# A change to a kernel

A Trainium2 kernel in raw Bass. Each change is traced through the code before it is run; then its result is given, and at the end why.

## The inputs

From the reference program:

~~~python
kernel_name = 'mk_prb_d1_jaxref_r4_9d34b8'
_drawn_inputs = setup_inputs
def setup_inputs(seed: int=0):
    np.random.seed(seed)
    _w = jnp.asarray
    def _L0_attn_setup():
        import jax, jax.numpy as jnp
        import numpy as np
        B, L, C, H, W = (4, 1024, 256, 16, 128)
        D = C // H
        STRIDE = W // 2
        def _local_attention(x, w_qkv, b_qkv, w_out, b_out):
            b, l, c = x.shape
            pad = -l % W
            x = jnp.pad(x, ((0, 0), (0, pad), (0, 0)))
            lp = l + pad
            qkv = (x @ w_qkv + b_qkv).reshape(b, lp, 3, H, D).transpose(2, 0, 3, 1, 4)
            q, k, v = (qkv[0], qkv[1], qkv[2])
            nw = (lp - W) // STRIDE + 1
            idx = jnp.arange(nw)[:, None] * STRIDE + jnp.arange(W)[None, :]
            qw = q[:, :, idx, :]
            kw = k[:, :, idx, :]
            vw = v[:, :, idx, :]
            scores = jnp.einsum('bhnqd,bhnkd->bhnqk', qw, kw) / jnp.sqrt(jnp.float32(D))
            probs = jax.nn.softmax(scores, axis=-1)
            ow = jnp.einsum('bhnqk,bhnkd->bhnqd', probs, vw)
            o = ow.transpose(0, 2, 3, 1, 4).reshape(b, nw * W, c)
            o = o @ w_out + b_out
            return o[:, :l, :]
        key = jax.random.key(seed)
        k0, k1, k2 = jax.random.split(key, 3)
        s = 0.02
        return {'x': jax.random.normal(k0, (B, L, C), jnp.float32), 'w_qkv': jax.random.normal(k1, (C, 3 * C), jnp.float32) * s, 'b_qkv': jnp.zeros((3 * C,), jnp.float32), 'w_out': jax.random.normal(k2, (C, C), jnp.float32) * s, 'b_out': jnp.zeros((C,), jnp.float32)}
    _L0_attn_in = _L0_attn_setup()
    def _L0_ffn_setup():
        import jax, jax.numpy as jnp
        import numpy as np
        TOP_K = 2
        key = jax.random.key(seed)
        k1, k2, k3, k4 = jax.random.split(key, 4)
        B, T, D, H, E = (2, 512, 256, 512, 8)
        x = jax.random.normal(k1, (B, T, D), dtype=jnp.float32)
        w12 = jax.random.normal(k2, (E, 2 * H, D), dtype=jnp.float32) * D ** (-0.5)
        w3 = jax.random.normal(k3, (E, D, H), dtype=jnp.float32) * H ** (-0.5)
        gate_w = jax.random.normal(k4, (E, D), dtype=jnp.float32) * D ** (-0.5)
        return {'x': x, 'w12': w12, 'w3': w3, 'gate_w': gate_w}
    _L0_ffn_in = _L0_ffn_setup()
    _d = {'L0_attn_x': _L0_attn_in['x'], 'L0_attn_w_qkv': _L0_attn_in['w_qkv'], 'L0_attn_b_qkv': _L0_attn_in['b_qkv'], 'L0_attn_w_out': _L0_attn_in['w_out'], 'L0_attn_b_out': _L0_attn_in['b_out'], 'L0_ffn_w12': _L0_ffn_in['w12'], 'L0_ffn_w3': _L0_ffn_in['w3'], 'L0_ffn_gate_w': _L0_ffn_in['gate_w']}
    _x0 = _d['L0_attn_x']
    _d['L0_attn_x'] = jax.random.normal(jax.random.fold_in(jax.random.key(seed), 1), (8, 512, 256), dtype=_x0.dtype)
    del _x0
    return _d
def setup_inputs(seed=0):
    import zlib
    import numpy as np
    out = dict(_drawn_inputs(seed))
    spreads = {'L0_attn_b_qkv': (0.0, 0.285), 'L0_attn_b_out': (0.0, 0.1)}
    factors = {'L0_attn_w_qkv': 7.014}
    for name, (base, spread) in spreads.items():
        noise = np.random.default_rng([zlib.crc32(name.encode()), seed]).standard_normal(out[name].shape)
        drawn = base * np.exp(spread * noise) if base else spread * noise
        out[name] = jnp.asarray(drawn.astype(out[name].dtype))
    for name, factor in factors.items():
        out[name] = (out[name] * factor).astype(out[name].dtype)
    return out
~~~

## The kernel

This version passes the check below. Parts that the changes do not touch are left out, as marked.

~~~python
from contextlib import ExitStack
import concourse.bass as bass
from concourse import mybir
F32 = mybir.dt.float32
BF16 = mybir.dt.bfloat16
F32R = mybir.dt.float32r
I32 = mybir.dt.int32
U32 = mybir.dt.uint32
ALU = mybir.AluOpType
ACT = mybir.ActivationFunctionType
AX_X = mybir.AxisListType.X
AX_XY = mybir.AxisListType.XY
P = 128
B, L, D = 8, 512, 256
NC_D = D // P
TB = L // P
NT = B * TB
H, HD = 16, 16
WIN, STRIDE = 128, 64
NWIN = L // WIN
SPAN = STRIDE * (NWIN - 1) + WIN
HH = H // 2
UNITS = 2 * NWIN
HQ = HH // 2
SCALE = float(HD) ** -0.5
E, FH = 8, 512
FC = FH // P
SLOT_TILES = (2 * B * L + E * (P - 1)) // P
XS_TILES = SLOT_TILES + 1
KT = 2 * NT
DUMP_ROW = 2 * B * L
EARLY = 4
FIRST_EXPERTS = 1
LATE = 6
PLACES_POOL = (0, 0, 8, 16)
PLACES_ACT = 24
PLACES_EACH = 4
PLACES_FROM = PLACES_POOL[-1] + PLACES_ACT
LAST = B - 1
MAP_UNIT = 2
EXTRA = 2
OWN = 3
LATER = {4: 2, 5: 0, 6: 1}
FIRST_LATER = min(LATER)
WE = NC_D * 2 * FH + FC * D
EPS = 1e-5
BANK = 512
FAR = -3.0e38
ROUND = 1.5 * 2.0 ** 23
GROUPS = ((0, 3), (3, 2), (5, 1))
NLEV = 6
STK = NLEV * HD
DEEP = STK + 2 * HH
BLOCKS = (0, 2, 1, 3)
CHUNKS = 4
NPART = 3
STACK_IN = (1 + len(GROUPS)) * 16
PARTS_OUT = (len(GROUPS) * 16, 16)
GROUP = 32
PLACES_A = 36
class Count:
    def __init__(self, start=0):
        self.n = start
    def add(self, k=1):
        self.n += k
        return self.n
    def now(self, less=0):
        return self.n - less
def wait_some(eng, sem, value):
    if not (isinstance(value, int) and value == 0):
        eng.wait_ge(sem, value)
def layer(nc, x, wqkv, bqk, bv, wout, bout, gate, wexp, out):
    with ExitStack() as ctx:
        def sb(name, shape, dt=F32):
            return ctx.enter_context(nc.sbuf_tensor(name, shape, dt))
        def shared(name, shape, dt):
            with nc.sbuf_tensor(name, shape, dt) as buffer:
                return buffer
        def sem(name):
            return ctx.enter_context(nc.semaphore(name))
        xn_dram = nc.dram_tensor("xn_scratch", (B * L, D), F32, kind="Internal").ap()
        ys_dram = nc.dram_tensor("ys_scratch", (DUMP_ROW + SLOT_TILES * P, D), F32, kind="Internal").ap()
        pd_dram = nc.dram_tensor("parts_scratch", (B, 2, 2, NLEV, P, SPAN), BF16, kind="Internal").ap()
        xt_dram = nc.dram_tensor("xt_scratch", (B, P, NC_D, SPAN), F32, kind="Internal").ap()
        rows_dram = nc.dram_tensor("rows_scratch", (EXTRA * L, D), F32, kind="Internal").ap()
        WS = shared("WS", [P, 2, 2, 2, NC_D, FH], F32R)
        XN = sb("XN", [P, NT, D])
        WALL = sb("WALL", [P, E * WE])
        QALL = sb("QS", [P, 2, H, SPAN], BF16)
        QS = QALL[0:STK]
        KS = sb("KS", [DEEP, 2, H, SPAN], BF16)
        HOT = sb("HOT", [DEEP, HH], BF16)[STK:DEEP]
        EJ = sb("EJ", [1, XS_TILES], I32)[:]
        XTS = shared("XTS", [P, 2, 2, NC_D, P], F32R)
        WORK = sb("WORK", [P, 4928])
        VW = sb("VW", [P, NWIN, HH, 3 * HD])
        WQKV = sb("WQKV", [P, NC_D, 3 * D])
        WOUT = sb("WOUT", [P, NC_D, D])
        BOUT = sb("BOUT", [P, D])
        IDF = sb("IDF", [P, P])
        GIDX, SIDX = sb("GIDX", [P, XS_TILES], U32)[:], sb("SIDX", [P, XS_TILES], U32)[:]
        IDB = IDF[:].bitcast(BF16).rearrange("p (n k) -> p n k", k=2)[:, :, 1]
        SIDE = sb("SIDE", [P, D])
        OTS = sb("OTS", [P, NC_D, P])
        SMALL = sb("SMALL", [P, 4 + HH])
        BQK, MNEG = SMALL[:, 0:4], SMALL[:, 4:4 + HH]
        MH = sb("MH", [P, 2, 2 * HH], BF16)
        UNIT = sb("UNIT", [P, 3 * HD])
        PW = sb("PW", [P, 2, NT])
        nq = 4 * SPAN // 2
        PARTS = WORK[:, 0:NPART * nq].bitcast(BF16).rearrange("p (l k t) -> p l k t", l=NPART, k=4)
        at = NPART * nq
        REST = WORK[:, at:at + SPAN]
        at += SPAN
        XNT = WORK[:, at:at + NC_D * SPAN].rearrange("p (c t) -> p c t", c=NC_D)
        at += NC_D * SPAN
        PT = WORK[:, at:at + 4 * BANK].rearrange("p (r n) -> p r n", r=4)
        assert at + 4 * BANK <= 4928
        at = 0
        def work(n):
            nonlocal at
            at += n
            assert at <= 4928
            return WORK[:, at - n:at]
        work(4 * D)
        XS = work(2 * D).rearrange("p (b n) -> p b n", b=2)
        HTS = work(FH).rearrange("p (c n) -> p c n", c=FC)
        assert at <= NPART * nq + SPAN
        at = NPART * nq + 3 * SPAN + 2 * BANK
        HID = work(2 * FH).rearrange("p (b n) -> p b n", b=2)
        YS = (SIDE[:], OTS[:].rearrange("p c n -> p (c n)"))
        at = 0
        def temp(n, dt=F32):
            nonlocal at
            at += n
            assert at <= E * WE
            v = WALL[:, at - n:at]
            return v if dt == F32 else v.bitcast(dt)
        at = EARLY * WE
        XT_HOME = [temp(NC_D * L) for _ in range(3)]
        GW = temp(NC_D * GROUP).rearrange("p (c e) -> p c e", c=NC_D)
        GTS = temp(2 * P).rearrange("p (b n) -> p b n", b=2)
        BV = temp(NC_D)
        BVB = temp(NC_D * P).rearrange("p (c n) -> p c n", c=NC_D)
        BEFORE = temp(P)
        ONES = temp(P)
        STAT = temp(NT * 6).rearrange("p (t s) -> p t s", s=6)
        MEAN, VAR, DIF, STD, RS, TMP = (temp(NT) for _ in range(6))
        G, EQ, KEY, G2, MASK = (temp(NT * E).rearrange("p (t e) -> p t e", e=E) for _ in range(5))
        REV = temp(E)
        KM = temp(NT)
        NINT = 3 + NT + XS_TILES + P + KT + 1 + XS_TILES
        INTS = temp(E + NINT, I32)
# ... lines 154 to 156 left out
        TOT, INC, EXC, RMASK = (temp(NT * E) for _ in range(4))
        M1, M2, E2, PA = (temp(NT) for _ in range(4))
        NTL, INCT, BASE = (temp(E) for _ in range(3))
        ONE8 = temp(E)
        CMP = temp(E * NT).rearrange("p (e t) -> p e t", e=E)
        CMPJ = temp(XS_TILES * E).rearrange("p (j e) -> p j e", e=E)
        EJF = temp(XS_TILES)
        CF = temp(E + NINT)
        TH = CF[:, E:E + NT]
        JI = CF[:, E + NT:E + NT + XS_TILES]
        n = E + NT + XS_TILES
        LANE = CF[:, n:n + P]
        KTI = CF[:, n + P:n + P + KT]
        LANE_OWN = CF[:, n + P + KT:n + P + KT + 1]
        DUMP = CF[:, n + P + KT + 1:n + P + KT + 1 + XS_TILES]
        SLOTF = temp(KT).rearrange("p (k t) -> p k t", k=2)
        TILE, IN_TILE, TMPS = (temp(KT) for _ in range(3))
        LESS = PICK.rearrange("p t e -> p (t e)")[:, 0:KT]
        HIT = CMPJ.rearrange("p j e -> p (j e)").bitcast(BF16).rearrange("p (s j) -> p s j", j=XS_TILES)
        flat = XN[:].rearrange("p t d -> p (t d)")
        TAG = flat[:, 4 * D:22 * D].bitcast(BF16).rearrange("p (s v j) -> p s v j", v=2, j=XS_TILES)
        PLACE_A = flat[:, 22 * D:31 * D].bitcast(BF16).rearrange("p (s m) -> p s m", m=P)
        DENS = flat[:, 31 * D:32 * D]
        PLACES_HOME = temp((KT - PLACES_A) * P // 2)
        PLACE_B = PLACES_HOME.bitcast(BF16).rearrange("p (s m) -> p s m", m=P)
# ... lines 182 to 184 left out
        XT = [v.rearrange("p (c n) -> p c n", c=NC_D)
              for v in (XT_HOME[0], probs[:, 0:n // 2], probs[:, n // 2:n], XT_HOME[1], XT_HOME[2],
                        spare[:, 0:n // 2], spare[:, n // 2:n], PLACES_HOME[:, 0:n // 2])]
        MAP = temp(2 * XS_TILES).rearrange("p (v j) -> p v j", v=2)
        MA, MB = temp(XS_TILES), temp(XS_TILES)
        def place(s):
            return PLACE_A[:, s, :] if s < PLACES_A else PLACE_B[:, s - PLACES_A, :]
        def values_of(n):
            return VW[:, n].rearrange("p h (k d) -> p k h d", k=3)[:, 0:3:2]
        def values_in(bk):
            return bk.rearrange("p (k h d) -> p k h d", k=2, d=HD)
        assert 2 * NT * D + NT * D == E * WE
        YG = WALL[:, 0:2 * NT * D].rearrange("p (t k d) -> p t k d", k=2, d=D)
        XR = WALL[:, 2 * NT * D:].rearrange("p (t d) -> p t d", d=D)
        PS = ctx.enter_context(nc.psum_tensor("PS", [P, 8 * BANK], F32))
        def bank(k, n=1):
            return PS[:, k * BANK:(k + n) * BANK]
        S_BANKS = bank(0, 2)
        ST_BANK = (bank(2), bank(3))
        O_SUMS, O_COUNTS = bank(4)[:, 0:D], bank(4)[:, D:2 * D]
        O_BANK, T_BANK, W_BANK, R_BANK = bank(4), bank(5), bank(6), bank(7)
        SHIFT_ROW = T_BANK[STK:DEEP, 0:P // 2].bitcast(BF16)
        TOK_BANK = (bank(5), bank(6))
        FIRST_BANK = (bank(2), bank(3), bank(0), bank(1))
        FIRST_VALUES = (bank(4), bank(7))
        G_BANK, BV_BANK = bank(7)[:, 0:NT * E], bank(7)[:, NT * E:NT * E + D]
        GT_BANK = bank(4)[:, 0:2 * P].rearrange("p (b n) -> p b n", b=2)
        HALF = NT // 2
        MAP_BANK = bank(7)[:, D:D + 2 * XS_TILES]
        PIECE = KT // 8
# ... lines 215 to 224 left out
        temps_done = sem("temps_done")
        xt_out = [None] + [sem(f"xt_out{b}") for b in range(1, B)]
        gates_full, gates_taken = sem("gates_full"), sem("gates_taken")
        xnt_in = sem("xnt_in")
# ... lines 229 to 258 left out
        y_stored = sem("y_stored")
        xs_in = [sem("xs_in0"), sem("xs_in1")]
        xt_full, xt_high, xt_free = sem("xt_full"), sem("xt_high"), sem("xt_free")
        rows_out = sem("rows_out")
        high_ready = [sem("high_ready0"), sem("high_ready1")]
        low_ready = [sem("low_ready0"), sem("low_ready1")]
        h1_full, tanh_ready, g_done = sem("h1_full"), sem("tanh_ready"), sem("g_done")
        h2_full, hid_done = sem("h2_full"), sem("hid_done")
        ht_full, ht_free = sem("ht_full"), sem("ht_free")
        y_full, ys_ready = sem("y_full"), sem("ys_ready")
        y_out = [sem("y_out0"), sem("y_out1")]
        rest_in = [sem(f"rest_in{b}") for b in range(B)]
        rows_in = [sem(f"rows_in{b}") for b in range(EXTRA)]
# ... lines 272 to 275 left out
        def counts():
            return {k: Count() for k in ("T", "W", "S", "ST", "O", "R", "PV", "NB", "QK")}
        CONSTS = 22
        IDENTITY_MADE = 3
        HOT_MADE = 8
        def weights_of(eng, j, half):
            at = eng.value_load(EJ[0:1, bass.ds(j, 1)], min_val=0, max_val=E - 1) * WE
            return WALL[:, bass.ds(at, 2 * NC_D * FH)].rearrange("p (c h n) -> p c h n", c=NC_D, h=2)[:, :, half, :]
        def low_part(eng, j, k, half):
            weights = weights_of(eng, j, half)
            eng.wait_ge(high_ready[half], j + 1)
            eng.tensor_tensor(out=WS[:, 1 - k, half, 1], in0=weights, in1=WS[:, 1 - k, half, 0].bitcast(F32),
                              op=ALU.subtract).then_inc(low_ready[half], 1)
# ... lines 289 to 294 left out
            def store_xn(g):
                sp.wait_ge(xn_ready, 8 * g + 8)
                sp.dma_start(nv[:, 8 * g:8 * g + 8, :], XN[:, 8 * g:8 * g + 8, :]).then_inc(xn_out, 16)
            def store_xt(src):
                sp.wait_ge(tok_free, 2 * src + 2)
                sp.dma_start(xt_dram[src], XT[src][:, :, 0:SPAN]).then_inc(xt_out[src], 16)
            def outs(nb, half):
                for n in (2 * half, 2 * half + 1):
                    blk = BLOCKS[n]
                    sp.wait_ge(parts_ready, nb * 4 + n + 1)
                    to = pd_dram[nb, blk // 2, blk % 2].rearrange("l p t -> p l t")
                    if blk < 2:
                        for l, (row, rows) in enumerate(GROUPS):
                            sp.dma_start(to[:, row:row + rows, :],
                                         PARTS[:, l:l + 1, blk, :].to_broadcast([P, rows, SPAN])
                                         ).then_inc(parts_out[blk], 16)
                    else:
                        sp.dma_start(to[:, 0:NPART, :], PARTS[:, :, blk, :]).then_inc(parts_out[blk], 16)
            def backs(nb, par, half):
                for blk in BLOCKS[2 * half:2 * half + 2]:
                    of = pd_dram[nb, blk // 2, half].rearrange("l (d h) t -> (l d) (h t)", h=HH)
                    sp.wait_ge(parts_out[blk], PARTS_OUT[blk // 2] * (nb + 1))
                    stack = (QS, KS)[blk // 2][0:STK, par, half * HH:(half + 1) * HH]
                    if blk < 2:
                        sp.dma_start(stack, of).then_inc(stack_in[par][half], 16)
                    else:
                        for row, rows in GROUPS:
                            sp.dma_start(stack[HD * row:HD * (row + rows)], of[0:HD * rows]
                                         ).then_inc(stack_in[par][half], 16)
# ... lines 324 to 332 left out
            def load_tokens(b, first=False):
                if not first:
                    sp.wait_ge(w_full, b * 8)
                sp.dma_start(XNT, xt_dram[b + 1]).then_inc(xnt_in, 16)
# ... lines 337 to 347 left out
            def load_experts(first, last):
                for e in range(first, last):
                    n = WE // CHUNKS
                    for c in range(CHUNKS):
                        w = slice(e * WE + c * n, e * WE + (c + 1) * n)
                        sp.dma_start(WALL[:, w], wexp[:, w]).then_inc(weights_in, 16)
            yv = ys_dram[0:DUMP_ROW].rearrange("(k t p) d -> p t k d", k=2, p=P)
            def rest(b):
                t = slice(b * TB, (b + 1) * TB)
                sp.dma_start(XR[:, t, :], xv[:, t, :]).then_inc(rest_in[b], 16)
                for k in range(2):
                    sp.dma_start(YG[:, t, k, :], yv[:, t, k, :]).then_inc(rest_in[b], 16)
            def rows_back(b):
                t = slice(b * TB, (b + 1) * TB)
                sp.dma_start(XN[:, t, :], rv[:, t, :]).then_inc(rows_in[b], 16)
                rest(b)
            def begin(b):
                if b:
                    sp.wait_ge(probs_ready, 2 * UNITS * b + 2)
                for half in range(2):
                    outs(b + 1, half)
                    backs(b + 1, (b + 1) % 2, half)
            def send(b):
                sp.wait_ge(r_free, b * NWIN + (NWIN + 1))
                t = slice(b * TB, (b + 1) * TB)
                sp.dma_start(ov[:, t, :], XN[:, t, :]).then_inc(out_done, 16)
            def keep(b):
                sp.wait_ge(r_free, (b + 1) * NWIN + 1)
                t = slice(b * TB, (b + 1) * TB)
                sp.dma_start(rv[:, t, :], XN[:, t, :]).then_inc(rows_out, 16)
# ... lines 378 to 390 left out
            def send_later(n, b):
                sp.wait_ge(later_ready, (n + 1) * TB)
                t = slice(b * TB, (b + 1) * TB)
                sp.dma_start(ov[:, t, :], XR[:, t, :]).then_inc(out_done, 16)
# ... lines 395 to 416 left out
        def _(pool):
            made = 0
            def one(ins):
                nonlocal made
                made += 1
                ins.then_inc(consts_made, 1)
                pool.wait_ge(consts_made, made)
# ... lines 424 to 456 left out
            def link(ins):
                ins.then_inc(pool_step, 1)
                pool.wait_ge(pool_step, step.add())
            def add_experts(o, v):
                for n in (E // 2, E // 4):
                    link(pool.tensor_tensor(out=v[:, :, 0:n], in0=v[:, :, 0:n], in1=v[:, :, n:2 * n], op=ALU.add))
                link(pool.tensor_tensor(out=o, in0=v[:, :, 0], in1=v[:, :, 1], op=ALU.add))
            def make_places(part):
                for i in range(PLACES_POOL[part], PLACES_POOL[part + 1]):
                    pool.tensor_scalar(out=place(i), in0=LANE, scalar1=IN_TILE[:, i:i + 1], scalar2=None,
                                       op0=ALU.is_equal, op1=ALU.bypass).then_inc(places_made, 1)
            def divide(w):
                pool.wait_ge(sides_ready, 2 * w + 2)
                pool.wait_ge(recip_ready, w + 1)
                wait_some(pool, r_full, w)
                pool.tensor_tensor(out=OTS[:].rearrange("p c n -> p (c n)"), in0=SIDE[:], in1=DENS, op=ALU.mult
                                   ).then_inc(turned_ready, 1)
            def combine(t, first, ready):
                total = XR[:, t, :]
                link(pool.tensor_tensor(out=total, in0=total, in1=first, op=ALU.add))
                link(pool.tensor_tensor(out=total, in0=total, in1=YG[:, t, 0, :], op=ALU.add))
                pool.tensor_tensor(out=total, in0=total, in1=YG[:, t, 1, :], op=ALU.add).then_inc(ready, 1)
            def own(b, n):
                pool.wait_ge(own_scaled, 2 * ((b - OWN) * TB + n + 1))
                pool.wait_ge(rest_in[b], 48)
                combine(b * TB + n, BOUT[:], own_ready)
            def later(b, n):
                pool.wait_ge(later_scaled, 2 * ((b - FIRST_LATER) * TB + n + 1))
                src = LATER[b]
                pool.wait_ge(rest_in[src], 48)
                if src < EXTRA:
                    pool.wait_ge(rows_in[src], 16)
                else:
                    pool.wait_ge(r_free, src * NWIN + n + 2)
                combine(src * TB + n, XN[:, src * TB + n, :], later_ready)
# ... lines 492 to 519 left out
            def gather(j):
                pool.indirect_dma_start(XS[:, j % 2, :], None, xn_dram,
                                        bass.IndirectOffsetOnAxis(GIDX[:, j:j + 1], 0)).then_inc(xs_in[j % 2], 16)
            def scatter(j):
                pool.indirect_dma_start(ys_dram, bass.IndirectOffsetOnAxis(SIDX[:, j:j + 1], 0),
                                        YS[j % 2], None).then_inc(y_out[j % 2], 16)
            pool.wait_ge(map_done, 1)
            for blk in range(4):
# ... lines 528 to 558 left out
        def _(act):
# ... lines 560 to 570 left out
            def take_sqrt(g):
                act.wait_ge(var_ready, g + 1)
                act.activation(STD[:, 8 * g:8 * g + 8], VAR[:, 8 * g:8 * g + 8], ACT.Sqrt).then_inc(std_ready, 1)
            def take_part(blk, bk, full, n):
                wait_some(act, parts_out[blk], PARTS_OUT[blk // 2] * ((c["NB"].add() - 1) // 4))
                act.wait_ge(full, n)
                act.activation(PARTS[:, 0, blk, :], bk[:, 0:SPAN], ACT.Identity,
                               bias=BQK[:, blk:blk + 1]).then_inc(part0_ready, 1)
            def load_expert(e):
                n = WE // CHUNKS
                for c in range(CHUNKS):
                    w = slice(e * WE + c * n, e * WE + (c + 1) * n)
                    act.dma_start(WALL[:, w], wexp[:, w]).then_inc(weights_in, 16)
            def hot_rows(par, half):
                act.activation(KS[STK:DEEP, par, half * HH:(half + 1) * HH, :],
                               HOT.unsqueeze(2).to_broadcast([2 * HH, HH, SPAN]), ACT.Copy).then_inc(hot_made, 1)
# ... lines 587 to 592 left out
            hot_rows(1, 1)
            def take_values(n, bk, full, ready):
                act.wait_ge(full[0], full[1])
                act.activation(values_of(n), values_in(bk), ACT.Copy).then_inc(ready, 1)
            def take_gates(b):
                act.wait_ge(gates_full, b + 1)
                act.activation(GTS[:, b % 2, :], GT_BANK[:, b % 2, :], ACT.Copy).then_inc(gates_taken, 1)
# ... lines 600 to 620 left out
            def take_shift(par, u):
                n, half = u // 2, u % 2
                to = QALL[STK:DEEP, par, half * HH:(half + 1) * HH, n * STRIDE:n * STRIDE + WIN]
                act.wait_ge(t_full, c["T"].add())
                act.activation(to, SHIFT_ROW.unsqueeze(1).to_broadcast([2 * HH, HH, WIN]), ACT.Copy
                               ).then_inc(t_free, 1)
            def exps(u, q):
                act.wait_ge(st_full, c["ST"].add())
                act.activation(PT[:, 2 * (u % 2) + q, :], ST_BANK[q], ACT.Exp, scale=SCALE).then_inc(probs_ready, 1)
            def sides():
                n = c["O"].add()
                act.wait_ge(o_full, n)
                wait_some(act, turned_ready, n - 1)
                act.activation(SIDE[:], O_SUMS, ACT.Copy).then_inc(sides_ready, 1)
                act.activation(DENS, O_COUNTS, ACT.Copy).then_inc(sides_ready, 1)
                act.wait_ge(sides_ready, 2 * n)
                act.sem_inc(o_free, 1)
            def scale(t, src, ready):
                act.wait_ge(rest_in[src], 48)
                for k in range(2):
                    act.activation(YG[:, t, k, :], YG[:, t, k, :], ACT.Copy, scale=PW[:, k, t:t + 1]).then_inc(ready, 1)
            def part_of_places(i):
                lo = PLACES_POOL[-1] + i * PLACES_EACH
                if i == 0:
                    act.wait_ge(tiles_ready, 2)
                for s in range(lo, lo + PLACES_EACH):
                    act.activation(place(s), LANE, ACT.Abs, bias=LESS[:, s:s + 1]).then_inc(apart, 1)
                act.wait_ge(apart, (i + 1) * PLACES_EACH)
                at = lo if lo < PLACES_A else lo - PLACES_A
                of = (PLACE_A if lo < PLACES_A else PLACE_B)[:, at:at + PLACES_EACH, :]
                act.activation(of, of, ACT.Relu, bias=ONE8[:, 0:1], scale=-1.0).then_inc(act_places, 1)
            def batch(b):
                last = b == LAST
                for u in range(UNITS):
# ... lines 655 to 662 left out
                    if b >= OWN and u % 2 == 1:
                        scale(b * TB + u // 2, b, own_scaled)
                    if b == 0 and u == 1:
                        act.wait_ge(gap_ready, 2)
                        act.activation(E2, PA, ACT.Exp).then_inc(e2_ready, 1)
                        act.wait_ge(xn_out, 64)
                    if u % 2 == 1:
# ... lines 670 to 684 left out
            for stage in range(2):
# ... lines 686 to 689 left out
                else:
                    for b in range(EXTRA, B):
                        batch(b)
                    break
                def high_part(j, k, half, used=None):
                    weights = weights_of(act, j, half)
                    if used is not None:
                        act.wait_ge((h1_full, h2_full)[half], used)
                    act.activation(WS[:, 1 - k, half, 0], weights, ACT.Copy
                                   ).then_inc(high_ready[half], 1)
                act.wait_ge(temps_done, 1)
                act.wait_ge(weights_in, 16 * E * CHUNKS)
                act.wait_ge(map_done, 1)
                high_part(0, 0, 0)
                high_part(0, 0, 1)
                act.wait_ge(probs_ready, c["ST"].now() + 2)
                def take_tanh(j, k):
                    act.wait_ge(h1_full, j + 1)
                    act.activation(HID[:, k, :], bank(2 * k), ACT.Tanh, scale=0.5).then_inc(tanh_ready, 1)
                def take_ht(j):
                    act.wait_ge(ht_full, j + 1)
                    act.activation(HTS, bank(6).rearrange("p (c n) -> p c n", c=FC), ACT.Copy).then_inc(ht_free, 1)
                def take_xt(j, k):
                    act.wait_ge(xt_full, j + 1)
                    act.activation(XTS[:, k, 0], bank(4 + k)[:, 0:D].rearrange("p (c n) -> p c n", c=NC_D),
                                   ACT.Copy).then_inc(xt_high, 1)
                def take_y(j, k, stored):
                    act.wait_ge(y_full, j + 1)
                    wait_some(act, y_out[k], 16 * stored)
                    act.activation(YS[k], bank(7)[:, 0:D], ACT.Copy).then_inc(ys_ready, 1)
                take_xt(0, 0)
                take_xt(1, 1)
                act.wait_ge(rows_out, 16 * EXTRA)
                high_part(1, 1, 0)
                take_tanh(0, 0)
                high_part(1, 1, 1)
                def tile(j, k, i):
                    high_part(j + 2, k, 0, j + 1)
                    take_tanh(j + 1, 1 - k)
                    take_ht(j)
                    take_xt(j + 2, k)
                    high_part(j + 2, k, 1, j + 1)
                    take_y(j, k, i)
                tile(0, 0, 0)
                tile(1, 1, 0)
# ... lines 735 to 742 left out
                act.wait_ge(high_ready[1], XS_TILES)
                act.sem_inc(phase_done, 1)
                act.wait_ge(phase_done, 3)
        @block.vector
        def _(dve):
            c = counts()
            step = Count()
            def link(ins):
                ins.then_inc(dve_step, 1)
                dve.wait_ge(dve_step, step.add())
            def tt(o, a, b, op):
                return dve.tensor_tensor(out=o, in0=a, in1=b, op=op)
            def ts(o, a, s1, s2, op0, op1):
                return dve.tensor_scalar(out=o, in0=a, scalar1=s1, scalar2=s2, op0=op0, op1=op1)
            def red(o, a, op, **kw):
                return dve.tensor_reduce(out=o, in_=a, axis=AX_X, op=op, **kw)
            def wide(v, n=E):
                return v.unsqueeze(2).to_broadcast([P, v.shape[1], n])
            for s in (r_free, w_free, ys_ready):
                dve.sem_inc(s, 1)
            dve.sem_inc(g_done, 2)
            dve.sem_inc(hid_done, 2)
            dve.sem_inc(xt_free, 2)
            def variance(g):
                lo, hi = 8 * g, 8 * g + 8
                dve.wait_ge(x_in[g], 16)
                for t in range(lo, hi):
                    dve.bn_stats(out=STAT[:, t, :], in_=XN[:, t, :]).then_inc(dve_step, 1)
                    step.add()
                dve.wait_ge(dve_step, step.now())
                me, mo = STAT[:, lo:hi, 1], STAT[:, lo:hi, 4]
                ve, vo = STAT[:, lo:hi, 2], STAT[:, lo:hi, 5]
                mean, var, dif, tmp = MEAN[:, lo:hi], VAR[:, lo:hi], DIF[:, lo:hi], TMP[:, lo:hi]
                tt(tmp, ve, vo, ALU.add).then_inc(dve_step, 1)
                step.add()
                tt(mean, me, mo, ALU.add).then_inc(dve_step, 1)
                step.add()
                link(tt(dif, me, mo, ALU.subtract))
                ts(mean, mean, 0.5, None, ALU.mult, ALU.bypass).then_inc(dve_step, 1)
                step.add()
                link(tt(dif, dif, dif, ALU.mult))
                link(ts(dif, dif, 0.25, EPS, ALU.mult, ALU.add))
                link(dve.scalar_tensor_tensor(out=var, in0=tmp, scalar=1.0 / D, in1=dif, op0=ALU.mult, op1=ALU.add))
                dve.sem_inc(var_ready, 1)
            def normalise(g):
                lo, hi = 8 * g, 8 * g + 8
                rs, var, tmp = RS[:, lo:hi], VAR[:, lo:hi], TMP[:, lo:hi]
                dve.wait_ge(std_ready, g + 1)
                link(dve.reciprocal(out=rs, in_=STD[:, lo:hi]))
                link(tt(tmp, rs, rs, ALU.mult))
                link(tt(tmp, tmp, var, ALU.mult))
                link(ts(tmp, tmp, -0.5, 1.5, ALU.mult, ALU.add))
                link(tt(rs, rs, tmp, ALU.mult))
                for t in range(lo, hi):
                    ts(XN[:, t, :], XN[:, t, :], MEAN[:, t:t + 1], RS[:, t:t + 1], ALU.subtract, ALU.mult
                       ).then_inc(xn_ready, 1)
            dve.wait_ge(consts_made, CONSTS)
            link(dve.tensor_copy(REV, CF[:, 0:E]))
            def split(n, first=False):
# ... lines 802 to 813 left out
                link(dve.tensor_copy(PARTS[:, 1, blk, :], REST))
                tt(PARTS[:, 2, blk, :], REST, PARTS[:, 1, blk, :], ALU.subtract).then_inc(parts_ready, 1)
            def route(half):
                ts_ = slice(half * HALF, (half + 1) * HALF)
                def top(scores, most, one_hot):
                    link(red(most, scores, ALU.max))
                    link(tt(EQ[:, ts_, :], scores, wide(most), ALU.is_equal))
                    link(tt(KEY[:, ts_, :], EQ[:, ts_, :], REV.unsqueeze(1).to_broadcast([P, HALF, E]), ALU.mult))
                    link(red(KM[:, ts_], KEY[:, ts_, :], ALU.max))
                    link(tt(one_hot, KEY[:, ts_, :], wide(KM[:, ts_]), ALU.is_equal))
# ... lines 824 to 827 left out
                top(g2, M2[:, ts_], oh2)
                tt(MASK[:, ts_, :], oh1, oh2, ALU.add).then_inc(mask_ready, 1)
                tt(PA[:, ts_], M2[:, ts_], M1[:, ts_], ALU.subtract).then_inc(gap_ready, 1)
            variance(0)
            variance(1)
# ... lines 833 to 843 left out
            def take_ranks():
                dve.wait_ge(ranks_full, 1)
                tot = TOT.rearrange("p (e t) -> p e t", e=E)
                link(dve.tensor_copy(RANK, bank(7)[:, 0:NT * E].rearrange("p (t e) -> p t e", e=E)))
                link(dve.tensor_copy(tot, bank(7)[:, NT * E:2 * NT * E].rearrange("p (t e) -> p e t", e=E)))
                dve.sem_inc(ranks_taken, 1)
                dve.sem_inc(early_done, 1)
                link(dve.tensor_tensor_scan(out=INC, data0=RMASK, data1=TOT, initial=0.0, op0=ALU.mult, op1=ALU.add))
                link(tt(EXC, INC, TOT, ALU.subtract))
            def bases():
                inc = INC.rearrange("p (e t) -> p e t", e=E)
                link(tt(CMP, inc[:, :, NT - 1:NT].to_broadcast([P, E, NT]),
                        TH.unsqueeze(1).to_broadcast([P, E, NT]), ALU.is_gt))
                link(red(NTL, CMP, ALU.add))
                link(dve.tensor_tensor_scan(out=INCT, data0=ONE8, data1=NTL, initial=0.0, op0=ALU.mult, op1=ALU.add))
                link(tt(BASE, INCT, NTL, ALU.subtract))
                link(ts(BASE, BASE, float(P), None, ALU.mult, ALU.bypass))
                dve.sem_inc(bases_ready, 1)
            def experts_of_tiles():
                link(tt(CMPJ, INCT.unsqueeze(1).to_broadcast([P, XS_TILES, E]), wide(JI), ALU.is_le))
                link(red(EJF, CMPJ, ALU.add))
                link(ts(EJF, EJF, float(E - 1), None, ALU.min, ALU.bypass))
                link(dve.tensor_copy(EJ, EJF[0:1, :]))
                dve.sem_inc(temps_done, 1)
            def shares():
                dve.wait_ge(e2_ready, 1)
                link(ts(M1, E2, 1.0, None, ALU.add, ALU.bypass))
                link(dve.reciprocal(out=M2, in_=M1))
                link(ts(PW[:, 0, :], M2, 0.5, None, ALU.mult, ALU.bypass))
                link(dve.scalar_tensor_tensor(out=PW[:, 1, :], in0=E2, scalar=0.5, in1=M2, op0=ALU.mult,
                                              op1=ALU.mult))
            def take_max():
                k = c["S"].now() % 2
                wait_some(dve, mh_ready, c["S"].now())
                dve.wait_ge(s_full, c["S"].add())
                red(MNEG, S_BANKS.rearrange("p (h k) -> p h k", k=WIN), ALU.max, negate=True).then_inc(s_free, 1)
                dve.wait_ge(s_free, c["S"].now())
                link(dve.tensor_copy(MH[:, k, 0:HH], MNEG))
                tt(MH[:, k, HH:2 * HH], MNEG, MH[:, k, 0:HH], ALU.subtract).then_inc(mh_ready, 1)
            take_max()
            take_max()
            dve.wait_ge(scored, B)
            link(tt(BOUT[:], BOUT[:], BV_BANK, ALU.add))
            take_max()
            route(0)
            def invert():
                n = c["O"].add()
                dve.wait_ge(sides_ready, 2 * n)
                dve.reciprocal(out=DENS, in_=DENS).then_inc(recip_ready, 1)
            def invert_last():
                n = c["O"].add()
                dve.wait_ge(sides_ready, 2 * n)
                for k in range(NC_D):
                    of = DENS[:, k * P:(k + 1) * P]
                    dve.reciprocal(out=of, in_=of).then_inc(recip_ready, 1)
            def project(b, n):
                t = b * TB + n
                total = BOUT[:] if b < OWN else XR[:, t, :]
                if b >= OWN:
                    dve.wait_ge(own_ready, (b - OWN) * TB + n + 1)
                dve.wait_ge(r_full, c["R"].add())
                tt(XN[:, t, :], R_BANK[:, 0:D], total, ALU.add).then_inc(r_free, 1)
            def tags(q):
                s = slice(q * PIECE, (q + 1) * PIECE)
                hit = HIT[:, (q % 2) * PIECE:(q % 2 + 1) * PIECE, :]
                link(tt(hit, JI.unsqueeze(1).to_broadcast([P, PIECE, XS_TILES]), wide(TILE[:, s], XS_TILES),
                        ALU.is_equal))
                tt(TAG[:, s, 0, :], hit, wide(KTI[:, s], XS_TILES), ALU.mult).then_inc(tags_made, 1)
                ts(TAG[:, s, 1, :], hit, LANE_OWN, None, ALU.mult, ALU.bypass).then_inc(tags_made, 1)
                if q:
                    dve.wait_ge(tags_made, 2 * q)
            def places():
                tt(PLACE_B[:, PLACES_FROM - PLACES_A:, :], LANE.unsqueeze(1).to_broadcast([P, KT - PLACES_FROM, P]),
                   wide(IN_TILE[:, PLACES_FROM:], P), ALU.is_equal).then_inc(places_made, KT - PLACES_FROM)
# ... lines 918 to 930 left out
            def finish_map():
                link(dve.tensor_copy(GIDX, MB))
                link(dve.tensor_copy(SIDX, MA))
                dve.sem_inc(map_done, 1)
            def ends(b):
                return b in (EXTRA - 1, LAST)
            def batch(b, first=None):
                last = b == LAST
                pending = b and not ends(b - 1)
# ... lines 940 to 985 left out
            for stage in range(2):
# ... lines 987 to 989 left out
                else:
                    for b in range(EXTRA, B):
                        batch(b)
                    break
                low_part(dve, 0, 0, 0)
                dve.wait_ge(r_free, c["R"].now() + 1)
                def gated(j, k):
                    dve.wait_ge(tanh_ready, j + 1)
                    dve.scalar_tensor_tensor(out=HID[:, k, :], in0=HID[:, k, :], scalar=1.0, in1=bank(2 * k),
                                             op0=ALU.add, op1=ALU.mult).then_inc(g_done, 1)
                def hidden(j, k):
                    dve.wait_ge(g_done, j + 3)
                    dve.wait_ge(h2_full, j + 1)
                    tt(HID[:, k, :], HID[:, k, :], bank(2 * k + 1), ALU.mult).then_inc(hid_done, 1)
                def low_xt(j, k):
                    dve.wait_ge(xt_high, j + 1)
                    tt(XTS[:, k, 1], bank(4 + k)[:, 0:D].rearrange("p (c n) -> p c n", c=NC_D),
                       XTS[:, k, 0].bitcast(F32), ALU.subtract).then_inc(xt_free, 1)
                low_xt(0, 0)
                low_xt(1, 1)
                low_part(dve, 0, 0, 1)
                low_part(dve, 1, 1, 0)
                gated(0, 0)
                hidden(0, 0)
                low_part(dve, 1, 1, 1)
                with dve.Fori(0, SLOT_TILES // 2) as i:
                    for k in range(2):
                        j = 2 * i + k
                        low_part(dve, j + 2, k, 0)
                        gated(j + 1, 1 - k)
                        low_xt(j + 2, k)
                        hidden(j + 1, 1 - k)
                        low_part(dve, j + 2, k, 1)
                dve.wait_ge(low_ready[1], XS_TILES)
                dve.sem_inc(phase_done, 1)
                dve.wait_ge(phase_done, 3)
        @block.tensor
        def _(pe):
            c = counts()
            def mm(o, a, b, start=True, stop=True):
                return pe.matmul(o, a, b, start=start, stop=stop)
            def project_block(o, blk, xt, full):
                for ch in range(NC_D):
                    last = mm(o, WQKV[:, ch, blk * P:(blk + 1) * P], xt[:, ch, 0:SPAN], ch == 0, ch == NC_D - 1)
                last.then_inc(full, 1)
            def project_values(o, n, xt, full):
                for ch in range(NC_D):
                    last = mm(o, xt[:, ch, n * STRIDE:n * STRIDE + WIN], WQKV[:, ch, 2 * D:3 * D],
                              ch == 0, ch == NC_D - 1)
                last.then_inc(full, 1)
            pe.wait_ge(consts_made, IDENTITY_MADE)
            def turn_pair(i):
                pe.wait_ge(xn_ready, 2 * i + 2)
                if i > 1:
                    pe.wait_ge(tok_free, i - 1)
                for ch in range(NC_D):
                    for k in range(2):
                        last = pe.transpose(TOK_BANK[i % 2][:, (2 * ch + k) * P:(2 * ch + k + 1) * P],
                                            XN[:, 2 * i + k, ch * P:(ch + 1) * P], IDF[:])
                last.then_inc(tok_full, 1)
            def gates(b):
                pe.wait_ge(tok_free, 2 * b + 2)
                if b == 0:
                    pe.wait_ge(values_taken, NWIN)
                for ch in range(NC_D):
                    for j in range(TB):
                        last = mm(GT_BANK[j * GROUP:(j + 1) * GROUP, b % 2, :], GW[:, ch, :],
                                  XT[b][:, ch, j * P:(j + 1) * P], ch == 0, ch == NC_D - 1)
                last.then_inc(gates_full, 1)
            def turn_gates(b):
                pe.wait_ge(gates_taken, b + 1)
                to = G_BANK.rearrange("p (b j e) -> p b j e", b=B, j=TB)[:, b]
                mm(to, GTS[:, b % 2, :], IDF[:].rearrange("p (j e) -> p j e", j=TB)[:, :, 0:E]).then_inc(scored, 1)
# ... lines 1063 to 1082 left out
            def queries_keys(blk):
                pe.wait_ge(w_free, c["W"].now() + 1)
                project_block(W_BANK[:, 0:SPAN], blk, XNT, w_full)
                c["W"].add()
            def values(n):
                pe.wait_ge(w_free, c["W"].now() + 1)
                project_values(W_BANK[:, 0:D], n, XNT, w_full)
                c["W"].add()
            def ranks():
                pe.wait_ge(mask_ready, 2)
                mm(bank(7)[:, 0:NT * E], BEFORE, MASK.rearrange("p t e -> p (t e)"))
                mm(bank(7)[:, NT * E:2 * NT * E], ONES, MASK.rearrange("p t e -> p (t e)")).then_inc(ranks_full, 1)
            def scores(par, u):
                n, half = u // 2, u % 2
                wait_some(pe, s_free, c["S"].now())
                w = slice(n * STRIDE, n * STRIDE + WIN)
                for h in range(HH):
                    last = mm(S_BANKS[:, h * WIN:(h + 1) * WIN], QS[:, par, half * HH + h, w],
                              KS[0:STK, par, half * HH + h, w])
                last.then_inc(s_full, 1)
                c["S"].add()
            def shift_row():
                g = c["T"].now()
                pe.wait_ge(mh_ready, g + 1)
                wait_some(pe, t_free, g)
                pe.transpose(SHIFT_ROW, MH[:, g % 2, :], IDB).then_inc(t_full, 1)
                c["T"].add()
            def shifted(par, u):
                n, half = u // 2, u % 2
                w = slice(n * STRIDE, n * STRIDE + WIN)
                pe.wait_ge(t_free, c["ST"].now() // 2 + 1)
                for q in range(2):
                    pe.wait_ge(probs_ready, c["ST"].now() + 1)
                    for hq in range(HQ):
                        h = q * HQ + hq
                        o = ST_BANK[q][:, hq * WIN:(hq + 1) * WIN]
                        last = mm(o, KS[:, par, half * HH + h, w], QALL[0:DEEP, par, half * HH + h, w])
                    last.then_inc(st_full, 1)
                    c["ST"].add()
# ... lines 1122 to 1139 left out
            def project():
                pe.wait_ge(turned_ready, c["R"].now() + 1)
                pe.wait_ge(r_free, c["R"].now() + 1)
                for ch in range(NC_D):
                    if c["R"].now() == B * NWIN - 1 and ch:
                        pe.wait_ge(turned_ready, B * NWIN + ch)
                    last = mm(R_BANK[:, 0:D], OTS[:, ch, :], WOUT[:, ch, :], ch == 0, ch == NC_D - 1)
                last.then_inc(r_full, 1)
                c["R"].add()
# ... lines 1149 to 1158 left out
            def slot_map():
                pe.wait_ge(r_free, c["R"].now() + 1)
                pe.wait_ge(places_made, KT - PLACES_ACT)
                pe.wait_ge(act_places, PLACES_ACT // PLACES_EACH)
                for q in range(8):
                    pe.wait_ge(tags_made, 2 * q + 2)
                    for s in range(q * PIECE, (q + 1) * PIECE):
                        last = mm(MAP_BANK, place(s), TAG[:, s, :, :].rearrange("p v j -> p (v j)"),
                                  s == 0, s == KT - 1)
                last.then_inc(map_full, 1)
            def batch(b, first=None):
                par, last, ends = b % 2, b == LAST, b in (EXTRA - 1, LAST)
                for u in range(UNITS):
# ... lines 1172 to 1204 left out
            for stage in range(2):
# ... lines 1206 to 1220 left out
                def tokens(j, k):
                    pe.wait_ge(xs_in[k], (j - k) * 8 + 16)
                    pe.wait_ge(xt_free, j + 1)
                    for ch in range(NC_D):
                        last = pe.transpose(bank(4 + k)[:, ch * P:(ch + 1) * P], XS[:, k, ch * P:(ch + 1) * P], IDF[:])
                    last.then_inc(xt_full, 1)
                def up(j, k, half):
                    full, free = ((h1_full, g_done), (h2_full, hid_done))[half]
                    if half == 0:
                        pe.wait_ge(xt_free, j + 3)
                    pe.wait_ge(low_ready[half], j + 1)
                    pe.wait_ge(free, j + 1)
                    n = 0
                    for ch in range(NC_D):
                        for lx, lw in ((0, 0), (0, 1), (1, 0)):
                            last = mm(bank(2 * k + half), XTS[:, k, lx, ch, :],
                                      WS[:, 1 - k, half, lw, ch, :], n == 0, n == 3 * NC_D - 1)
                            n += 1
                    last.then_inc(full, 1)
                def turn_hidden(j, k):
                    pe.wait_ge(hid_done, j + 3)
                    pe.wait_ge(ht_free, j + 1)
                    for f in range(FC):
                        last = pe.transpose(bank(6)[:, f * P:(f + 1) * P], HID[:, k, f * P:(f + 1) * P], IDF[:])
                    last.then_inc(ht_full, 1)
                def down(j, at):
                    pe.wait_ge(ht_free, j + 2)
                    pe.wait_ge(ys_ready, j + 1)
                    for f in range(FC):
                        last = mm(bank(7)[:, 0:D], HTS[:, f, :],
                                  WALL[:, bass.ds(at + 2 * NC_D * FH + f * D, D)], f == 0, f == FC - 1)
                    last.then_inc(y_full, 1)
                def expert(j):
                    return pe.value_load(EJ[0:1, bass.ds(j, 1)], min_val=0, max_val=E - 1) * WE
# ... lines 1255 to 1274 left out
_NAMES = ("L0_attn_x", "L0_attn_w_qkv", "L0_attn_b_qkv", "L0_attn_w_out", "L0_attn_b_out", "L0_ffn_w12", "L0_ffn_w3",
          "L0_ffn_gate_w")
def kernel(**inputs):
# ... lines 1278 to 1281 left out
    def down(w):
        return w.reshape(-1, P, w.shape[-1]).transpose(1, 0, 2).reshape(P, -1)
    def by_lane(w):
        return np.swapaxes(w.reshape(*w.shape[:-1], 4, HH, HD), -1, -2).reshape(w.shape)
# ... lines 1286 to 1300 left out
    args = [nc.dram_tensor(k, v.shape, mybir.dt.from_np(v.dtype), kind="ExternalInput").ap()
            for k, v in arrays.items()]
    args.append(nc.dram_tensor("out_0", (B * L, D), F32, kind="ExternalOutput").ap())
# ... lines 1304 to 1307 left out
~~~

## The check

Each version is built for the chip and then run in the instruction-level simulator with its race detector on. The run must end, and the outputs must be finite and agree with the reference within bounds. A version can fail by a data race, a semaphore race, a deadlock, NaN or inf, wrong values, a read of memory that it has not written, or a refusal by the build. The simulator fills memory that was never written with NaN and refuses most reads of bytes that still belong to an earlier tile. The race detector takes semaphore waits and drains, with what follows from them, as order. Queue order serves between TensorE's matmuls and transposes, except in the row-tile case below; on another engine it does not order a compute instruction's write after an earlier compute instruction's read, whatever the distance. It also counts as data races, when nothing orders them, two engines on one PSUM bank and 32-partition quadrant, reads included; two matmuls from different row tiles of one tiling mode into one bank and quadrant; and two Pool instructions in which different Q7 cores both read or both write the same 16 partitions, the cores being counted from each operand's start partition. A wait on an engine's compute instruction covers its earlier compute instructions. Most reads of SBUF or PSUM bytes last written under another tensor's name are refused, padding included.

## Change 1, to the kernel above

~~~diff
--- before.py
+++ after.py
@@ -262,7 +262,7 @@
         rows_out = sem("rows_out")
         high_ready = [sem("high_ready0"), sem("high_ready1")]
         low_ready = [sem("low_ready0"), sem("low_ready1")]
-        h1_full, tanh_ready, g_done = sem("h1_full"), sem("tanh_ready"), sem("g_done")
+        h1_full, silu_ready = sem("h1_full"), sem("silu_ready")
         h2_full, hid_done = sem("h2_full"), sem("hid_done")
         ht_full, ht_free = sem("ht_full"), sem("ht_free")
         y_full, ys_ready = sem("y_full"), sem("ys_ready")
@@ -703,9 +703,9 @@
                 high_part(0, 0, 0)
                 high_part(0, 0, 1)
                 act.wait_ge(probs_ready, c["ST"].now() + 2)
-                def take_tanh(j, k):
+                def take_silu(j, k):
                     act.wait_ge(h1_full, j + 1)
-                    act.activation(HID[:, k, :], bank(2 * k), ACT.Tanh, scale=0.5).then_inc(tanh_ready, 1)
+                    act.activation(HID[:, k, :], bank(2 * k), ACT.Silu).then_inc(silu_ready, 1)
                 def take_ht(j):
                     act.wait_ge(ht_full, j + 1)
                     act.activation(HTS, bank(6).rearrange("p (c n) -> p c n", c=FC), ACT.Copy).then_inc(ht_free, 1)
@@ -721,11 +721,11 @@
                 take_xt(1, 1)
                 act.wait_ge(rows_out, 16 * EXTRA)
                 high_part(1, 1, 0)
-                take_tanh(0, 0)
+                take_silu(0, 0)
                 high_part(1, 1, 1)
                 def tile(j, k, i):
                     high_part(j + 2, k, 0, j + 1)
-                    take_tanh(j + 1, 1 - k)
+                    take_silu(j + 1, 1 - k)
                     take_ht(j)
                     take_xt(j + 2, k)
                     high_part(j + 2, k, 1, j + 1)
@@ -760,7 +760,7 @@
                 return v.unsqueeze(2).to_broadcast([P, v.shape[1], n])
             for s in (r_free, w_free, ys_ready):
                 dve.sem_inc(s, 1)
-            dve.sem_inc(g_done, 2)
+            dve.sem_inc(silu_ready, 2)
             dve.sem_inc(hid_done, 2)
             dve.sem_inc(xt_free, 2)
             def variance(g):
@@ -869,9 +869,8 @@
                 dve.wait_ge(e2_ready, 1)
                 link(ts(M1, E2, 1.0, None, ALU.add, ALU.bypass))
                 link(dve.reciprocal(out=M2, in_=M1))
-                link(ts(PW[:, 0, :], M2, 0.5, None, ALU.mult, ALU.bypass))
-                link(dve.scalar_tensor_tensor(out=PW[:, 1, :], in0=E2, scalar=0.5, in1=M2, op0=ALU.mult,
-                                              op1=ALU.mult))
+                link(dve.tensor_copy(PW[:, 0, :], M2))
+                link(tt(PW[:, 1, :], E2, M2, ALU.mult))
             def take_max():
                 k = c["S"].now() % 2
                 wait_some(dve, mh_ready, c["S"].now())
@@ -993,12 +992,8 @@
                     break
                 low_part(dve, 0, 0, 0)
                 dve.wait_ge(r_free, c["R"].now() + 1)
-                def gated(j, k):
-                    dve.wait_ge(tanh_ready, j + 1)
-                    dve.scalar_tensor_tensor(out=HID[:, k, :], in0=HID[:, k, :], scalar=1.0, in1=bank(2 * k),
-                                             op0=ALU.add, op1=ALU.mult).then_inc(g_done, 1)
                 def hidden(j, k):
-                    dve.wait_ge(g_done, j + 3)
+                    dve.wait_ge(silu_ready, j + 3)
                     dve.wait_ge(h2_full, j + 1)
                     tt(HID[:, k, :], HID[:, k, :], bank(2 * k + 1), ALU.mult).then_inc(hid_done, 1)
                 def low_xt(j, k):
@@ -1009,14 +1004,12 @@
                 low_xt(1, 1)
                 low_part(dve, 0, 0, 1)
                 low_part(dve, 1, 1, 0)
-                gated(0, 0)
                 hidden(0, 0)
                 low_part(dve, 1, 1, 1)
                 with dve.Fori(0, SLOT_TILES // 2) as i:
                     for k in range(2):
                         j = 2 * i + k
                         low_part(dve, j + 2, k, 0)
-                        gated(j + 1, 1 - k)
                         low_xt(j + 2, k)
                         hidden(j + 1, 1 - k)
                         low_part(dve, j + 2, k, 1)
@@ -1225,7 +1218,7 @@
                         last = pe.transpose(bank(4 + k)[:, ch * P:(ch + 1) * P], XS[:, k, ch * P:(ch + 1) * P], IDF[:])
                     last.then_inc(xt_full, 1)
                 def up(j, k, half):
-                    full, free = ((h1_full, g_done), (h2_full, hid_done))[half]
+                    full, free = ((h1_full, silu_ready), (h2_full, hid_done))[half]
                     if half == 0:
                         pe.wait_ge(xt_free, j + 3)
                     pe.wait_ge(low_ready[half], j + 1)
~~~

### Trace

1. The hunks in order.
 - Semaphores: `tanh_ready` and `g_done` go; `silu_ready` comes.
 - ACT: `take_tanh` becomes `take_silu`, which reads `bank(2 * k)`, writes `HID[:, k, :]` with `ACT.Silu` at default scale, and increments `silu_ready`.
 - ACT calls: two call sites renamed, with the same indices.
 - DVE start: the credit of 2 moves from `g_done` to `silu_ready`.
 - `shares`: `PW` loses its factor 0.5 in both rows.
 - DVE: `gated` is deleted, and `hidden` waits `silu_ready` at j + 3.
 - DVE calls: `gated(0, 0)` and `gated(j + 1, 1 - k)` deleted.
 - PE `up`: half 0 takes `silu_ready` as its free semaphore.

2. Values. Before, ACT made tanh(h/2) and DVE made (tanh(h/2) + 1)·h, which is 2·silu(h). That was multiplied by the second projection and finally by `PW`, which held 0.5/(1+e2) and 0.5·e2/(1+e2). Now HID starts as silu(h), and `PW` holds M2 = 1/(1+e2) and E2·M2. The halving and the doubling cancel on both sides. The `down` product is linear in HID, so the result is unchanged. `scale` applies `PW` once to each k.

3. `shares` order. `M1` is linked, then `reciprocal` into `M2` is linked, and then the copy and the product read `M2`. Each `link` increments `dve_step` and waits for it. `E2` is covered by `dve.wait_ge(e2_ready, 1)`. Both operands of `tt(PW[:, 1, :], E2, M2, ALU.mult)` are [P, NT] views in SBUF starting at partition 0, and so is `PW[:, 1, :]`. The number of links is still four, so the step counter stays consistent.

4. Is `ACT.Silu` legal here? The Trainium skill's ScalarE page lists `Silu` among the activation functions and lets ScalarE read PSUM. The output is F32 SBUF, [P, 512], which is HID's slot size 2·FH/2. The input is one bank of 512 fp32. No scale or bias is passed, so func(h) is the full silu. The engine's table load is placed by the compiler back end according to that page. Accuracy of this fit is not stated there, though it replaces a tanh expression of the same value.

5. Semaphore values for `hidden`. After the start, `silu_ready` = 2. `take_silu(0, 0)` brings 3, and `hidden(0, 0)` waits 3. For j = 2i + k in the loop, `hidden(j + 1, 1 - k)` waits j + 4. The credit plus tiles 0..j+1 gives 2 + j + 2 = j + 4, met exactly by the silu of that tile. Middle trip, j = 34: `hidden(35, 1)` waits 38 = 2 + 36. Last trip: SLOT_TILES = 9208 // 128 = 71, so i runs to 34, j = 69, and `hidden(70, 0)` waits 73 = 2 + 71. The order of ACT's write of HID before DVE's read and write of the same tile is given by this wait.

6. Does PE overwrite `bank(2 * k)` before its reader ends? `up(j, k, 0)` waits `silu_ready` ≥ j + 1. For j = 0 and 1 the credit of 2 passes. For j = 2 the wait is 3, which is silu(0) complete on bank 0. For j = 36 it is 37 = 2 + silus 0..34, the last user of that bank. For j = 70 it is 71 = 2 + 69, silus 0..68. DVE no longer reads this bank, so ACT's increment alone is enough. `hidden` reads only `bank(2 * k + 1)`, whose free semaphore `hid_done` is untouched.

7. Can different increments meet one wait? `silu_ready` now has two incrementers, DVE (2) and ACT (1 each), where `g_done` had only DVE. The question is whether an ACT increment could come before the DVE credit. ACT passes `act.wait_ge(temps_done, 1)` before any `take_silu`, and `temps_done` is incremented by DVE in `experts_of_tiles`, long after `dve.sem_inc(silu_ready, 2)` in DVE's stream. Every ACT increment is therefore ordered after the credit. ACT's own increments rise in queue order. PE waits of 1 and 2 can only be met by the credit, and each higher wait by one definite silu.

8. Does `take_silu` overwrite HID while PE still transposes the older tile, or while DVE still multiplies it? `take_silu(j + 1, 1 - k)` in `tile(j)` comes after `take_ht(j - 1)` of the previous tile. That one waits `ht_full` ≥ j, so `turn_hidden(j - 1)` is complete. `turn_hidden(j - 1)` itself waited `hid_done` ≥ j + 2, which is `hidden(j - 1)`. Example: silu(2) into HID slot 0 follows `take_ht(0)`, hence the transposes of tile 0 and `hidden(0)`. For silu(1), slot 1 has no older tile, and the earlier `PT` contents are under the same preceding waits as the tanh write had. The deleted `gated` waits are not part of this chain.

9. What else did `gated`'s `tanh_ready` wait cover on DVE?
 - `low_part(j + 2, k, half)` rewrites `WS[:, 1 - k, half, 1]`. It waits `high_ready[half]` ≥ j + 3, and ACT's `high_part` first waited `h1_full` or `h2_full` ≥ j + 1, so PE's reads of tile j's weights are done.
 - `low_xt(j + 2, k)` rewrites `XTS[:, k, 1]` after `xt_high` ≥ j + 3, from an ACT write to `XTS[:, k, 0]` that itself needs PE's reads of tile j finished. It follows `take_silu(j + 1)` on ACT, so the order formerly taken from `tanh_ready` still comes through `xt_high`.
 - Tile 0: `low_part(dve, 1, 1, 0)` waits `high_ready[0]` ≥ 2, after ACT's `rows_out` wait. `hidden(0, 0)` then waits on silu(0).
 Nothing is left hanging on the removed wait.

10. Deadlock. DVE only loses a blocking instruction. PE's half 0 is released by ACT earlier than by DVE before. ACT's order is the same, with the same waits. `take_silu(j + 1)` needs `up(j + 1, ·, 0)`, which needs silu(j − 1), already behind it on ACT, and `low_ready[0]` ≥ j + 2, made by DVE one tile earlier. No new cycle appears.

11. Bank first use. `up(0, 0, 0)` writes bank 0 after `low_ready[0]` ≥ 1, issued by DVE after its `take_max` reads. `up(1, 1, 0)` writes bank 2 after `low_ready[0]` ≥ 2, following ACT's `high_part(1, 1, 0)`, which is after the exps. The free semaphore never supplied these orders.

12. The ACT loop tail and the PE main loop are partly left out. A leftover mention of `g_done` or `tanh_ready` there cannot be excluded from the printed lines, but none is printed.

13. Forecast. The riskiest new access is ACT's production of HID, with bank 2k freed for PE on it. It is closed by `dve.wait_ge(silu_ready, j + 3)`, by PE's wait at j + 1, and by `take_ht`'s `ht_full` wait. The two-engine semaphore is ordered by `temps_done`, and the factor 2 is balanced in `PW`. The version should pass. The residual risk lies in support or accuracy of `Silu`.

Verdict before the run: it passes the check (chance of passing: 84 in 100).

### Result

The version passed the check.

## Why change 1 passed

A near version deadlocked:

~~~text
DeadlockException: Deadlock detected!
simulate(): machine quiescent with 18 timeline(s) still parked — deadlock:
  Core 0: ACT waits for PE, PE waits for ACT.
  The program has branches, so an instruction said to be still to come may never run.
  Core 0: ACT is stuck at I-1819 (Activation, kernel.py:708): h1_full (Sem187) is 0 and must be >= 1. PE I-5144 (Matmult, kernel.py:1022) would add 1, but comes 5 instructions after I-5139, where PE is stuck; 2 more instructions would add to it.
[cut]
~~~

From that version to this one:

~~~diff
--- before.py
+++ after.py
@@ -761,4 +761,5 @@
             for s in (r_free, w_free, ys_ready):
                 dve.sem_inc(s, 1)
+            dve.sem_inc(silu_ready, 2)
             dve.sem_inc(hid_done, 2)
             dve.sem_inc(xt_free, 2)
~~~

The easiest break is the start of the semaphore ring. `up(j, k, 0)` waits `silu_ready` at j + 1 before it writes `bank(2 * k)`, while `take_silu(j, k)` increments that semaphore only after `h1_full` reaches j + 1. Tile 0 would therefore wait on its own result. `dve.sem_inc(silu_ready, 2)` gives the credit for the two empty banks, so tiles 0 and 1 start and tile 2 waits for 3, which is silu(0) done on bank 0. The same 2 makes `hidden` right: its wait at j + 3 names silu j exactly.

The near version lacks only that line. Its message shows ACT at `h1_full`, 0 where 1 is needed, and PE stuck at I-5139, 5 instructions before I-5144, which would add the 1. Six matmuls make up one `up` (NC_D times three), so I-5139 fits the first of `up(0, 0, 0)`. The message does not print PE's semaphore; `silu_ready` at 0 against a wait for 1 is likely, and it agrees with "PE waits for ACT".

The deciding rule comes from the code: a free semaphore waited at j + 1 over two banks needs a start of 2 if tiles 0 and 1 are both to start without waiting for a reader, and here `hidden`'s wait at j + 3 counts on that 2. Values hold too: `gated` made 2·silu(h), and removing it is balanced by dropping both factors 0.5 in `shares`.

The trace in hindsight. Steps 5 and 6 decided it: the credit of 2 makes PE's wait at j + 1 and DVE's wait at j + 3 name the right silu, from tile 0 to tile 70. Step 7 ordered the credit before every ACT increment through `temps_done`. Step 8 leaned on the earlier tanh write for the old `PT` bytes, and step 9 on a PE loop order that is not fully printed; step 12 left stray uses of the old names open. The pass settles these for the simulator, with `Silu` support and its accuracy within the check's bounds. A run of this version on a chip is not run.

To carry over. When a producer's ready semaphore also takes over as the buffer's free semaphore, check that it inherits the initial credit (one per buffer), that the consumer's threshold includes it, and that the credit is ordered before the producer's increments. When the new producer changes the scale of the value, check that the compensating factor changes with it.
